# A change to a kernel

A Trainium2 kernel in raw Bass. Each change is traced through the code before it is run; then its result is given, and at the end why.

## The inputs

From the reference program:

~~~python
kernel_name = 'mk_adaln_d1_jaxref_r8_f7d8bc'
~~~

The reference program's inputs, by name, type and shape:

~~~text
L0_attn_x: float32 [16, 512, 128]
L0_attn_Win: float32 [128, 256]
L0_attn_bin_: float32 [256]
L0_attn_Bp: float32 [256, 16]
L0_attn_Cp: float32 [16, 256]
L0_attn_Dp: float32 [256]
L0_attn_Wout: float32 [256, 128]
L0_attn_bout: float32 [128]
L0_ffn_Wr: float32 [128, 8]
L0_ffn_br: float32 [8]
L0_ffn_W1: float32 [8, 128, 512]
L0_ffn_b1: float32 [8, 512]
L0_ffn_g1: float32 [8, 512]
L0_ffn_be1: float32 [8, 512]
L0_ffn_W2: float32 [8, 512, 128]
L0_ffn_b2: float32 [8, 128]
L0_ffn_g2: float32 [8, 128]
L0_ffn_be2: float32 [8, 128]
L0_c: float32 [16, 128]
L0_wmod: float32 [128, 768]
~~~

## The kernel

This version passes the check below. Parts that the changes do not touch are left out, as marked.

~~~python
from contextlib import ExitStack
import concourse.bass as bass
from concourse import mybir
def adaln_ssm_moe_kernel(nc, x_in, win_in, bin_in, bp_in, cp_in, dp_in, wout_in, bout_in, wr_in, br_in,
                         w1_in, b1_in, g1_in, be1_in, w2_in, b2_in, g2_in, be2_in, c_in, wmod_in, out):
    F32, F32R, BF16 = mybir.dt.float32, mybir.dt.float32r, mybir.dt.bfloat16
    I32, U32 = mybir.dt.int32, mybir.dt.uint32
    ALU = mybir.AluOpType
    ACT = mybir.ActivationFunctionType
    AX = mybir.AxisListType.X
    B, L, D = x_in.shape
    P = 128
    J = L // P
    T = B * L
    NT = T // P
    DI, NS = bp_in.shape
    CI = DI // P
    E, _, F = w1_in.shape
    CF = F // P
    TOPK = 2
    EPS = 1e-5
    DECAY = 0.9
    REGION = T + P
    EXPERT_TILES = TOPK * NT + E - 1
    SPARE = E * REGION
    NSPARE = EXPERT_TILES - TOPK * NT
    ROW = D + 2
    NOWHERE = 65536.0
# ... lines 29 to 31 left out
    rows_d = nc.dram_tensor("expert_rows", (SPARE + NSPARE * P, ROW), F32, kind="Internal").ap()
    results_d = nc.dram_tensor("expert_results", (TOPK * T, D), F32, kind="Internal").ap()
    results_v = results_d.rearrange("(n p k) d -> p n (k d)", p=P, k=TOPK)
    sums_d = nc.dram_tensor("column_sums", (2, E, D), F32, kind="Internal").ap()
    gates_d = nc.dram_tensor("gate_b_rows", (1, B * D), F32, kind="Internal").ap()
    with ExitStack() as ctx:
        def sb(name, shape, dt=F32):
            return ctx.enter_context(nc.sbuf_tensor(name, shape, dt))
        def sem(name):
            return ctx.enter_context(nc.semaphore(name))
        bank = [ctx.enter_context(nc.psum_tensor(f"bank{n}", [P, 512], F32)) for n in range(8)]
        X = sb("X", [P, NT, D])
        W1hi = sb("W1hi", [P, E, F], F32R)
        W1lo = sb("W1lo", [P, E, F], F32R)
        W2 = sb("W2", [P, E * CF, D])
# ... lines 47 to 49 left out
        gb_rows = sb("gb_rows", [P, B, D])
# ... lines 51 to 74 left out
        g1r = sb("g1r", [E * CF, P])
        be1r = sb("be1r", [E * CF, P])
        g1T = sb("g1T", [P, E * CF])
        be1_g1m = sb("be1_g1m", [P, E * CF, 2])
        means = gb_rows
        b2_rows = c2[0:2, :, :]
        w2_sums = means[0:2, 0:E, :]
        b1f = sb("b1f", [E, F])
        b1hi = sb("b1hi", [E, F], F32R)
        b1lo = sb("b1lo", [E, F], F32R)
        b1_parts = sb("b1_parts", [2, E, F], F32R)
        onesr = sb("onesr", [2, P], F32R)
        onesf = sb("onesf", [2, P])
        offs = sb("offs", [P, P], I32)
        ident = sb("ident", [P, P])
        before = sb("before", [P, P], BF16)
# ... lines 91 to 139 left out
        w1_raw = [t[:].rearrange("p e i -> p (e i)")[:, 0:W1E * F].rearrange("p (e f) -> p e f", e=W1E)
                  for t in (past, hop)]
# ... lines 142 to 147 left out
        SLOTS = 4
# ... lines 149 to 166 left out
        Y_SLOTS = 8
# ... lines 168 to 173 left out
        XL = B // 2
# ... lines 175 to 178 left out
        w2_loaded, gains_loaded, rows_loaded = (
            sem("w2_loaded"), sem("gains_loaded"), sem("rows_loaded"))
        b2_loaded = sem("b2_loaded")
        w1hi_ready, w1lo_ready = sem("w1hi_ready"), sem("w1lo_ready")
        spare_stored = sem("spare_stored")
        pool_consts = sem("pool_consts")
        dve_setup, act_setup, pe_setup = sem("dve_setup"), sem("act_setup"), sem("pe_setup")
# ... lines 186 to 200 left out
        sums_done, sums_copied, sums_stored, sums_loaded, w2_ready = (
            sem("sums_done"), sem("sums_copied"), sem("sums_stored"), sem("sums_loaded"), sem("w2_ready"))
# ... lines 203 to 217 left out
        PER = 16 * J * TOPK
        def on(i, n):
            return not isinstance(i, int) or 0 <= i < n
        FIRST1, LOOP1, LAST1 = -2, (6, B - 2), B + 2
        TURN = 8
        FIRST2, LOOP2, LAST2 = -1, (8, (EXPERT_TILES - 2) // TURN * TURN), EXPERT_TILES + 5
        assert B % 2 == 0 and E == B // 2
        def norms(s):
            return slice(0 if on(s - 1, EXPERT_TILES) else 1, 2 if on(s - 4, EXPERT_TILES) else 1)
        def run(engine, step, first, loop, last):
            for s in range(first, loop[0]):
                step(s, s % 2, s // 2)
            with engine.Fori(loop[0] // 2, loop[1] // 2) as pair:
                step(pair * 2, 0, pair)
                step(pair * 2 + 1, 1, pair)
            for s in range(loop[1], last + 1):
                step(s, s % 2, s // 2)
        def run_tiles(engine, step, name=None, experts=None, oldest=0):
            def load(start, count):
                if experts is None:
                    return None
                _, values = nc.values_load_multi_w_load_instructions(
                    experts[0:1, bass.ds(start + -oldest % 4, count)], engines=(name,), min_val=0, max_val=E - 1,
                    skip_runtime_bounds_check_because="a count of experts, cut off at E - 1")
                return values
            def peeled(begin, end):
                start = max(begin + oldest, 0)
                loaded = load(start, min(end + oldest + 2, EXPERT_TILES) - start)
                for s in range(begin, end):
                    step(s, s % TURN, lambda k: loaded[s + k - start])
            peeled(FIRST2, LOOP2[0])
            with engine.Fori(LOOP2[0] // TURN, LOOP2[1] // TURN) as turn:
                loaded = load(turn * TURN + oldest, TURN + 2)
                for n in range(TURN):
                    step(turn * TURN + n, n, lambda k: loaded[k - oldest + n])
            peeled(LOOP2[1], LAST2 + 1)
        def wide(ap):
            return ap.rearrange("p (o d) -> p o d", o=1)
        def tiles(b):
            return bass.ds(b * J, J)
        @block.sync
        def _(sp):
            sp.dma_start(c_sb[:], c_in).then_inc(mod_loaded, 16)
            sp.dma_start(wmod[:], wmod_in).then_inc(mod_loaded, 16)
            NX = NT // XL
            sp.dma_start(X[:, 0:NX, :], x_v[:, 0:NX, :]).then_inc(x_loaded[0], 16)
            sp.dma_start(g1r[:], g1_in.rearrange("e (c p) -> (e c) p", p=P)).then_inc(gains_loaded, 16)
            sp.dma_start(be1r[:], be1_in.rearrange("e (c p) -> (e c) p", p=P)).then_inc(gains_loaded, 16)
            sp.dma_start(b1f[:], b1_in).then_inc(gains_loaded, 16)
            sp.dma_start(W2[:], w2_in.rearrange("e (c p) d -> p (e c) d", p=P)).then_inc(w2_loaded, 16)
            sp.dma_start(win[:], win_in).then_inc(small_loaded, 16)
            sp.dma_start(wout[:], wout_in.rearrange("(c p) d -> p c d", p=P)).then_inc(small_loaded, 16)
            sp.dma_start(bp[:], bp_in.rearrange("(c p) s -> p c s", p=P)).then_inc(small_loaded, 16)
            sp.dma_start(cp[:], cp_in).then_inc(small_loaded, 16)
            sp.dma_start(bcol[:], bin_in.rearrange("(c p) -> p c", p=P), allow_slow_non_contiguous=True).then_inc(small_loaded, 16)
            sp.dma_start(dcol[:], dp_in.rearrange("(c p) -> p c", p=P), allow_slow_non_contiguous=True).then_inc(small_loaded, 16)
            sp.dma_start(boutc[:], bout_in.rearrange("(p o) -> p o", o=1), allow_slow_non_contiguous=True).then_inc(small_loaded, 16)
            sp.dma_start(wr[:], wr_in).then_inc(small_loaded, 16)
            sp.dma_start(br[:], br_in.rearrange("(o e) -> o e", o=1).broadcast_to([P, E])).then_inc(small_loaded, 16)
            sp.dma_start(X[:, NX:2 * NX, :], x_v[:, NX:2 * NX, :]).then_inc(x_loaded[1], 16)
            def on_every_partition(src):
                return src.rearrange("(o e) d -> o e d", o=1).broadcast_to([P, E, D])
            def load_w1(n):
                if n >= 2:
                    sp.wait_ge(w1lo_ready, n - 1)
                sp.dma_start(w1_raw[n % 2], w1_in[n * W1E:(n + 1) * W1E].rearrange("e p f -> p e f")).then_inc(w1_loaded[n % 2], 16)
            load_w1(0)
            load_w1(1)
# ... lines 286 to 292 left out
            sp.dma_start(be2[:], on_every_partition(be2_in)).then_inc(rows_loaded, 16)
            sp.wait_ge(dve_setup, SETUP_GB)
            sp.dma_start(gates_d.rearrange("o (b d) -> (o b) d", b=B), gb_raw[:]).then_inc(gb_stored, 16)
            sp.wait_ge(sums_copied, 1)
            sp.dma_start(sums_d, w2_sums).then_inc(sums_stored, 16)
            sp.wait_ge(sums_stored, 16)
            for to, row in ((c2[:], 0), (means[:, 0:E, :], 1)):
                sp.dma_start(to, sums_d[row:row + 1].broadcast_to([P, E, D])).then_inc(sums_loaded, 16)
            sp.wait_ge(dve_setup, SETUP_END)
            sp.wait_ge(act_setup, 2)
            sp.dma_start(b1_parts[0:1, :, :].bitcast(F32), b1hi[:].bitcast(F32)).then_inc(b1_stored, 16)
            sp.dma_start(b1_parts[1:2, :, :].bitcast(F32), b1lo[:].bitcast(F32)).then_inc(b1_stored, 16)
            sp.wait_ge(dve_setup, SETUP_PADDING)
            for n in range(NSPARE):
                sp.dma_start(rows_d[SPARE + n * P:SPARE + (n + 1) * P, :], padding[:]).then_inc(spare_stored, 16)
            sp.wait_ge(table_step, 1)
            for e in range(E):
                n = sp.value_load(cnt_i[0:1, e:e + 1], min_val=0, max_val=T)
                sp.dma_start(rows_d[bass.ds(n + e * REGION, P), :], padding[:]).then_inc(padding_stored, 16)
            sp.wait_ge(table_ready, 1)
            starts = [sp.value_load(tile_row[0:1, n:n + 1], min_val=0, max_val=SPARE + (NSPARE - 1) * P) for n in range(SLOTS)]
# ... lines 314 to 317 left out
            def load_rows(i, n, start):
                sp.dma_start(hrow[n], rows_d[bass.ds(start, P), :]).then_inc(hrow_loaded[n], 16)
            def first_row(i):
                return sp.value_load(tile_row[0:1, bass.ds(i, 1)], min_val=0, max_val=SPARE + (NSPARE - 1) * P)
            def load_next(i, n):
                start = first_row(i)
                sp.wait_ge(t3_done, i - 3)
                sp.wait_ge(targets_ready, i - 3)
                load_rows(i, n, start)
            for n in range(SLOTS):
                load_rows(n, n, starts[n])
            sp.wait_ge(gb_stored, 16)
            sp.wait_ge(w2_ready, 1)
            sp.dma_start(gb_rows[:], gates_d.rearrange("o (b d) -> o b d", b=B).broadcast_to([P, B, D])).then_inc(gb_loaded, 16)
            with sp.Fori(1, EXPERT_TILES // SLOTS) as turn:
                for n in range(SLOTS):
                    load_next(turn * SLOTS + n, n)
            for i in range(EXPERT_TILES // SLOTS * SLOTS, EXPERT_TILES):
                load_next(i, i % SLOTS)
            for q in range(2):
                sp.wait_ge(results_stored[q], 16 * ((EXPERT_TILES + 1 - q) // 2))
            def load_results(b, n):
                sp.dma_start(y01[n], results_v[:, tiles(b), :]).then_inc(y01_loaded[n], 16)
            def store_out(b):
                sp.wait_ge(o_ready, b + 1)
                sp.dma_start(out_v[:, tiles(b), :], X[:, tiles(b), :]).then_inc(out_stored, 16)
# ... lines 344 to 355 left out
        def _(pool):
            nc.gpsimd.iota(offs[:], pattern=[[1, P]], base=0, channel_multiplier=-1).then_inc(pool_consts, 1)
            nc.gpsimd.iota(iota_ei[:], pattern=[[1, E]], base=0, channel_multiplier=0).then_inc(pool_consts, 1)
            nc.gpsimd.iota(token_i[:], pattern=[[TOPK * P, NT]], base=0, channel_multiplier=TOPK).then_inc(pool_consts, 1)
            nc.gpsimd.iota(it_i[:], pattern=[[1, EXPERT_TILES]], base=0, channel_multiplier=0).then_inc(pool_consts, 1)
            nc.gpsimd.memset(decay[:], DECAY).then_inc(pool_consts, 1)
            nc.gpsimd.memset(ones[:], 1.0).then_inc(pool_consts, 1)
            nc.gpsimd.memset(b2_rows, 0.0).then_inc(pool_consts, 1)
            pool.wait_ge(pool_consts, 7)
            for n in range(E // W1E):
                part = slice(n * W1E, (n + 1) * W1E)
                pool.wait_ge(w1_loaded[n % 2], n // 2 * 16 + 16)
                nc.gpsimd.tensor_copy(W1hi[:, part, :], w1_raw[n % 2]).then_inc(w1hi_ready, 1)
                pool.wait_ge(w1hi_ready, n + 1)
                nc.gpsimd.tensor_tensor(W1lo[:, part, :], w1_raw[n % 2], W1hi[:, part, :], ALU.subtract).then_inc(w1lo_ready, 1)
            def store_rows(b, q):
                pool.wait_ge(rows_ready, b + 1)
                pool.wait_ge(ids_ready, b + 1)
                pool.wait_ge(slot_ready, b + 1)
                pool.nop(nofuse=True)
                for j in range(J):
                    for k in range(TOPK):
                        nc.gpsimd.indirect_dma_start(
                            out=rows_d, out_offset=bass.IndirectOffsetOnAxis(ap=slot[q][:, j, k:k + 1], axis=0),
                            in_=rows[q][:, j, :], in_offset=None).then_inc(rows_stored[q], 16)
            with pool.Fori(0, B - 1, 2) as b:
                for q in range(2):
                    store_rows(b + q, q)
            def store_results(i, n, first, expert):
                q = n % 2
                pool.wait_ge(targets_ready, i + 1)
                if not first:
                    pool.wait_ge(results_stored[q], (i - q) * 8)
                nc.gpsimd.tensor_copy(target[q][:], targets[:, bass.ds(i, 1)]).then_inc(target_ready, 1)
                pool.wait_ge(vs_ready, i + 1)
                nc.gpsimd.tensor_tensor(wide(y[q][:]), wide(vs[q]), be2[:, bass.ds(expert, 1), :], ALU.add).then_inc(y_ready, 1)
                pool.wait_ge(target_ready, i + 1)
                pool.wait_ge(y_ready, i + 1)
                pool.nop(nofuse=True)
                nc.gpsimd.indirect_dma_start(
                    out=results_d, out_offset=bass.IndirectOffsetOnAxis(ap=target[q][:], axis=0),
                    in_=y[q][:], in_offset=None, bounds_check=TOPK * T - 1, oob_is_err=False,
                ).then_inc(results_stored[q], 16)
            pool.wait_ge(rows_loaded, 32)
            pool.wait_ge(table_ready, 1)
            def turn_of_results(turn, count, first):
                _, expert = nc.values_load_multi_w_load_instructions(
                    pool_experts[0:1, bass.ds(turn * TURN, count)], engines=(mybir.EngineType.Pool,), min_val=0,
                    max_val=E - 1, skip_runtime_bounds_check_because="a count of experts, cut off at E - 1")
                for n in range(count):
                    store_results(turn * TURN + n, n, first and n < 2, expert[n])
            turn_of_results(0, TURN, True)
            with pool.Fori(1, EXPERT_TILES // TURN) as turn:
                turn_of_results(turn, TURN, False)
            turn_of_results(EXPERT_TILES // TURN, EXPERT_TILES % TURN, False)
            with pool.Fori(0, B // 2) as pair:
                for q in range(2):
                    b = pair * 2 + q
                    pool.wait_ge(ygb_ready, b + 1)
                    nc.gpsimd.tensor_tensor(X[:, tiles(b), :], ygb[q][:], X[:, tiles(b), :], ALU.add).then_inc(o_ready, 1)
        @block.scalar
        def _(act):
            act.wait_ge(mod_loaded, 32)
            nc.scalar.activation(c_act[:], c_sb[:], ACT.Silu).then_inc(act_setup, 1)
            act.wait_ge(gains_loaded, 48)
            act.wait_ge(dve_setup, SETUP_PADDING)
            nc.scalar.activation(b1hi[:], b1f[:], ACT.Copy).then_inc(act_setup, 1)
            nc.scalar.activation(onesr[:], onesf[:], ACT.Copy).then_inc(act_setup, 1)
            def normalise(b, dst, x_tiles, rs_, nm_, ready):
                for j in range(J):
                    ins = nc.scalar.activation(dst[:, j:j + 1, :], X[:, bass.ds(b * J + j, 1), :], ACT.Identity,
                                               bias=nm_[:, x_tiles + j:x_tiles + j + 1],
                                               scale=rs_[:, x_tiles + j:x_tiles + j + 1])
                ins.then_inc(ready, 1)
            def mixer_step(s, q, e):
                if on(s - 2, B):
                    act.wait_ge(nm_ready, s + 2)
                    normalise(s - 2, n2[q], 0, rs[1 - q], nm[1 - q], n2_ready)
                if on(s, B):
                    act.wait_ge(xi0_done, s + 1)
                    nc.scalar.activation(xi[q][:, 0, :], bank[1][:], ACT.Silu, bias=bcol[:, 0:1]).then_inc(xi0_ready, 1)
                    act.wait_ge(xi1_done, s + 1)
                    nc.scalar.activation(xi[q][:, 1, :], bank[2][:], ACT.Silu, bias=bcol[:, 1:2]).then_inc(xi1_ready, 1)
                if on(s - 2, B):
                    act.wait_ge(t2_done, s - 1)
                    nc.scalar.activation(h2T[q][:], bank[6][:], ACT.Identity, bias=mod[:, 3, bass.ds(s - 2, 1)],
                                         scale=mod[:, 4, bass.ds(s - 2, 1)]).then_inc(h2T_ready, 1)
                if on(s + 1, B):
                    act.wait_ge(nm_ready, s + 2)
                    normalise(s + 1, n1[1 - q], J, rs[1 - q], nm[1 - q], n1_ready)
                if on(s, B):
                    act.wait_ge(u_done, s + 1)
                    nc.scalar.activation(skip[q][:], bank[4][:], ACT.Identity, bias=ga_bout[:, bass.ds(s, 1)],
                                         scale=mod[:, 2, bass.ds(s, 1)]).then_inc(skip_ready, 1)
                if isinstance(s, int) and s == -1:
                    act.wait_ge(dve_setup, SETUP_END)
                if on(s + 1, B):
                    act.wait_ge(t1_done, s + 2)
                    nc.scalar.activation(h1T[1 - q][:], bank[0][:], ACT.Identity, bias=mod[:, 0, bass.ds(s + 1, 1)],
                                         scale=mod[:, 1, bass.ds(s + 1, 1)]).then_inc(h1T_ready, 1)
                if on(s - 2, B):
                    act.wait_ge(back_done, s - 1)
                    if on(s - 4, B):
                        act.wait_ge(rows_stored[q], (s - 2 - q) * (PER // 2))
                    nc.scalar.activation(rows[q][:, :, 0:D], bank[6][:].rearrange("p (j d) -> p j d", j=J),
                                         ACT.Copy).then_inc(rows_ready, 1)
            run(act, mixer_step, FIRST1, LOOP1, LAST1)
            act.wait_ge(ids_ready, B)
            nc.scalar.activation(gate[:, 0, :], lead[:], ACT.Sigmoid)
            nc.scalar.activation(gate[:, 1, :], lead[:], ACT.Sigmoid, scale=-1.0).then_inc(gate_ready, 1)
            nc.scalar.activation(root_of_eps[:], eps[:], ACT.Sqrt)
            def expert_step(s, n, _):
                q = n % 2
                if on(s + 1, EXPERT_TILES):
                    act.wait_ge(t3_done, s + 2)
                    nc.scalar.activation(h3hi[1 - q][:], bank[7 - q][:, 0:P], ACT.Copy).then_inc(h3hi_ready, 1)
                if on(s, EXPERT_TILES):
                    act.wait_ge(h_done, s + 1)
                    nc.scalar.activation(r[q][:], bank[1 + q][:], ACT.Relu).then_inc(r_ready, 1)
                if on(s - 3, EXPERT_TILES):
                    act.wait_ge(v0_ready, s - 2)
                    if on(s - 5, EXPERT_TILES):
                        act.wait_ge(vg_ready, s - 4)
                    nc.scalar.activation(v[1 - q][:], v0[1 - q], ACT.Relu).then_inc(v_ready, 1)
                if on(s - 1, EXPERT_TILES):
                    act.wait_ge(tr_done, s)
                    nc.scalar.activation(rT[1 - q][:], bank[3 * q][:], ACT.Copy).then_inc(rT_ready, 1)
                if on(s - 6, EXPERT_TILES):
                    act.wait_ge(vg_ready, s - 5)
                    act.wait_ge(rse_ready, s - 2)
                    if on(s - 8, EXPERT_TILES):
                        act.wait_ge(y_ready, s - 7)
                    nc.scalar.activation(vs[q], vg[q][:], ACT.Copy, scale=rse[q][:, 1:2]).then_inc(vs_ready, 1)
                if on(s - 1, EXPERT_TILES) or on(s - 4, EXPERT_TILES):
                    both = norms(s)
                    act.wait_ge(mve_ready, s)
                    nc.scalar.activation(sde[q][:, both], mve[q][:, both, 1], ACT.Sqrt, bias=eps[:]).then_inc(sde_ready, 1)
            run_tiles(act, expert_step)
            def gate_first(b, n, loaded, first):
                q = n % 2
                act.wait_ge(y01_loaded[n], loaded)
                if not first:
                    act.wait_ge(ysum_ready, b - 1)
                for j in range(J):
                    ins = nc.scalar.activation(y0g[q][:, j, :], y01[n][:, j, 0:D], ACT.Copy,
                                               scale=gate[:, 0, bass.ds(b * J + j, 1)])
                ins.then_inc(y0g_ready, 1)
# ... lines 503 to 508 left out
        def _(dve):
            vec = nc.vector
            done = [0]
            def mark(ins):
                ins.then_inc(dve_setup, 1)
                done[0] += 1
# ... lines 515 to 525 left out
            mark(vec.memset(padding[:], 0.0))
            dve.wait_ge(dve_setup, 1)
            mark(vec.memset(padding[:, D:D + 1], NOWHERE))
            assert done[0] == SETUP_PADDING
            dve.wait_ge(pe_setup, 1)
            mark(vec.tensor_copy(cT[:], bank[0][:, 0:B]))
            assert done[0] == SETUP_CT
            dve.wait_ge(pe_setup, 2)
            m = bank[1][:, 0:5 * B].rearrange("p (m b) -> p m b", m=5)
            vec.tensor_copy(mod[:, 0, :], m[:, 0, :])
# ... lines 536 to 539 left out
            mark(vec.tensor_scalar(gb_sign[:], bank[2][0:B, 0:D], 0.0, 2.0, ALU.is_ge, ALU.mult))
            dve.wait_ge(dve_setup, 4)
            vec.tensor_scalar(mod_sign[:], mod_sign[:], -1.0, None, ALU.add)
            mark(vec.tensor_scalar(gb_sign[:], gb_sign[:], -1.0, None, ALU.add))
            dve.wait_ge(dve_setup, 5)
            vec.tensor_tensor(mod_abs[:], mod_sign[:], m[:, 2, :], ALU.mult)
            mark(vec.tensor_tensor(gb_abs[:], gb_sign[:], bank[2][0:B, 0:D], ALU.mult))
            dve.wait_ge(dve_setup, 6)
            vec.scalar_tensor_tensor(mod[:, 2, :], mod_abs[:], 0.25, mod_sign[:], ALU.max, ALU.mult)
            mark(vec.scalar_tensor_tensor(gb_raw[:], gb_abs[:], 0.25, gb_sign[:], ALU.max, ALU.mult))
            assert done[0] == SETUP_GB
            dve.wait_ge(pe_setup, 3)
            vec.tensor_copy(g1T[:], bank[4][:, 0:E * CF])
            vec.tensor_scalar(be1_g1m[:, :, 1], bank[4][:, 0:E * CF], 1.0 / F, None, ALU.mult)
            mark(vec.tensor_copy(be1_g1m[:, :, 0], bank[4][:, E * CF:2 * E * CF]))
            assert done[0] == SETUP_SUMS
            dve.wait_ge(act_setup, 2)
            mark(vec.tensor_tensor(b1lo[:], b1f[:], b1hi[:], ALU.subtract))
            def mixer_step(s, q, e):
                p = 1 - q
                both = slice(0 if on(s - 1, B) else J, 2 * J if on(s + 2, B) else J)
                a, b, c = s - 1, s + 2, s - 3
                any_norm = on(a, B) or on(b, B)
                if on(a, B):
# ... lines 564 to 625 left out
                def square(n):
                    if any_norm:
                        dve.wait_ge(newton[n - 1][2] if n else guess_ready, s + 3)
                        vec.tensor_tensor(sq[q][:, both], rs[q][:, both], rs[q][:, both], ALU.mult).then_inc(newton[n][0], 1)
                def times_v(n):
                    if any_norm:
                        dve.wait_ge(newton[n][0], s + 3)
                        vec.scalar_tensor_tensor(hv[q][:, both], sq[q][:, both], -0.5, ve[q][:, both], ALU.mult,
                                                 ALU.mult).then_inc(newton[n][1], 1)
                def refine(n):
                    if any_norm:
                        dve.wait_ge(newton[n][1], s + 3)
                        vec.scalar_tensor_tensor(rs[q][:, both], hv[q][:, both], 1.5, rs[q][:, both], ALU.add,
                                                 ALU.mult).then_inc(newton[n][2], 1)
# ... lines 640 to 684 left out
                times_v(2)
                refine(2)
                if any_norm:
                    dve.wait_ge(newton[2][2], s + 3)
                    vec.scalar_tensor_tensor(nm[q][:, both], mv[q][:, both, 0], -1.0, rs[q][:, both], ALU.mult,
                                             ALU.mult).then_inc(nm_ready, 1)
                if isinstance(s, int) and s == 0:
                    dve.wait_ge(sums_done, 1)
                    dve.wait_ge(b2_loaded, 16)
                    for half in range(2):
                        part = slice(half * E // 2, (half + 1) * E // 2)
                        ins = vec.tensor_tensor(w2_sums[:, part, :], bank[6 + half][0:2, :].rearrange("k (e d) -> k e d", d=D),
                                                b2_rows[:, part, :], ALU.add)
                    ins.then_inc(sums_copied, 1)
            mixer_step(FIRST1, 0, FIRST1 // 2)
            dve.wait_ge(dve_setup, 7)
            dve.wait_ge(small_loaded, 16 * 9)
            vec.tensor_scalar(ga_bout[:], mod[:, 2, :], boutc[:], None, ALU.mult)
            dve.wait_ge(pe_setup, 4)
            mark(vec.tensor_tensor(cpT[:], bank[3][:, 0:CI * NS].rearrange("p (c s) -> p c s", c=CI), bp[:], ALU.mult))
            dve.wait_ge(dve_setup, 10)
            mark(vec.tensor_reduce(ccol[:], cpT[:], axis=AX, op=ALU.add))
            dve.wait_ge(dve_setup, 11)
            for ch in range(CI):
                vec.tensor_scalar(wz[:, ch, :], wout[:, ch, :], ccol[:, ch:ch + 1], None, ALU.mult)
                ins = vec.tensor_scalar(wu[:, ch, :], wout[:, ch, :], dcol[:, ch:ch + 1], None, ALU.mult)
            mark(ins)
            assert done[0] == SETUP_END
            run(dve, mixer_step, FIRST1 + 1, LOOP1, LAST1)
            ticks = [0]
            def link(ins):
                ins.then_inc(table_step, 1)
                ticks[0] += 1
                dve.wait_ge(table_step, ticks[0])
            dve.wait_ge(count_done, 1)
# ... lines 720 to 725 left out
            link(vec.tensor_tensor_scan(ends[:], ones_e[:], nt_f[:], 0.0, ALU.mult, ALU.add))
            dve.wait_ge(w1lo_ready, E // W1E)
            for e in range(E):
                vec.tensor_scalar(past[:, e, :], it_f[:], ends[:, e:e + 1], None, ALU.is_ge)
# ... lines 730 to 732 left out
            link(vec.tensor_reduce(tile_hop[:], hop[:].rearrange("p e i -> p i e"), axis=AX, op=ALU.add))
            vec.tensor_scalar(pe_experts[:, 2:2 + EXPERT_TILES], tile_e[:], float(E - 1), None, ALU.min)
            vec.tensor_scalar(pool_experts[:], tile_e[:], float(E - 1), None, ALU.min)
            vec.tensor_scalar(dve_experts[:, 1:1 + EXPERT_TILES], tile_e[:], float(E - 1), None, ALU.min)
            vec.scalar_tensor_tensor(tile_row[:], it_f[:], float(P), tile_hop[:], ALU.mult, ALU.add).then_inc(table_ready, 1)
            dve.wait_ge(table_ready, 1)
            dve.wait_ge(sums_loaded, 32)
            for n in range(E * CF):
                ins = vec.scalar_tensor_tensor(W2[:, n, :], W2[:, n, :], g1T[:, n:n + 1], means[:, n // CF, :],
                                               ALU.mult, ALU.subtract)
            ins.then_inc(w2_ready, 1)
            dve.wait_ge(rows_loaded, 32)
            def target_of(i, n):
                dve.wait_ge(hrow_loaded[n], (i + SLOTS - n) * 4)
                vec.scalar_tensor_tensor(targets[:, bass.ds(i, 1)], hrow[n][:, D + 1:D + 2], tile_e[:, bass.ds(i, 1)],
                                         hrow[n][:, D:D + 1], ALU.not_equal, ALU.add).then_inc(targets_ready, 1)
            def expert_step(s, n, expert):
                q, p = n % 2, 1 - n % 2
                if on(s - 3, EXPERT_TILES):
# ... lines 752 to 754 left out
                    vec.scalar_tensor_tensor(wide(v0[p]), wide(bank[4 + p][:, 0:D]), rse[q][:, 0:1],
                                             c2[:, bass.ds(e3, 1), :], ALU.mult, ALU.add).then_inc(v0_ready, 1)
                if on(s - 2, EXPERT_TILES) or on(s - 5, EXPERT_TILES):
                    both = norms(s - 1)
# ... lines 759 to 762 left out
                if on(s - 5, EXPERT_TILES):
                    e = expert(-5)
                    vec.scalar_tensor_tensor(wide(vg[p][:]), wide(v[p][:]), mve[p][:, 1, 0:1], g2[:, bass.ds(e, 1), :],
                                             ALU.subtract, ALU.mult).then_inc(vg_ready, 1)
                if on(s + 1, EXPERT_TILES):
                    dve.wait_ge(h3hi_ready, s + 2)
                    vec.tensor_tensor(h3lo[p][:], bank[6 + p][:, 0:P], h3hi[p][:], ALU.subtract).then_inc(h3lo_ready, 1)
                if on(s - 4, EXPERT_TILES):
                    dve.wait_ge(v_ready, s - 3)
# ... lines 772 to 792 left out
            def sums(b, n, first):
                q = n % 2
                dve.wait_ge(y0g_ready, b + 1)
                for j in range(J):
                    ins = vec.scalar_tensor_tensor(ysum[q][:, j, :], y01[n][:, j, D:2 * D], gate[:, 1, bass.ds(b * J + j, 1)],
                                                   y0g[q][:, j, :], ALU.mult, ALU.add)
                ins.then_inc(ysum_ready, 1)
                dve.wait_ge(ysum_ready, b + 1)
                if not first:
                    dve.wait_ge(o_ready, b - 1)
                vec.tensor_tensor(ygb[q][:], ysum[q][:], gb_rows[:, bass.ds(b, 1), :].broadcast_to([P, J, D]),
                                  ALU.mult).then_inc(ygb_ready, 1)
# ... lines 805 to 810 left out
        def _(pe):
            mm, tr = nc.tensor.matmul, nc.tensor.transpose
            pe.wait_ge(dve_setup, SETUP_PADDING)
            pe.wait_ge(act_setup, 1)
            tr(bank[0][:, 0:B], c_act[:], ident[0:B, 0:B]).then_inc(pe_setup, 1)
            pe.wait_ge(dve_setup, SETUP_CT)
            for n in range(5):
                mm(bank[1][:, n * B:(n + 1) * B], wmod[:, n * D:(n + 1) * D], cT[:], start=True, stop=True)
            mm(bank[2][0:B, 0:D], cT[:], wmod[:, 5 * D:6 * D], start=True, stop=True).then_inc(pe_setup, 1)
            pe.wait_ge(gains_loaded, 48)
            tr(bank[4][:, 0:E * CF], g1r[:], ident[0:E * CF, 0:E * CF])
            tr(bank[4][:, E * CF:2 * E * CF], be1r[:], ident[0:E * CF, 0:E * CF]).then_inc(pe_setup, 1)
            pe.wait_ge(small_loaded, 16 * 9)
            for ch in range(CI):
                ins = tr(bank[3][:, ch * NS:(ch + 1) * NS], cp[:, ch * P:(ch + 1) * P], ident[0:NS, 0:NS])
            ins.then_inc(pe_setup, 1)
            pe.wait_ge(dve_setup, SETUP_SUMS)
            pe.wait_ge(w2_loaded, 16)
            for e in range(E):
                for ch in range(CF):
                    ins = mm(bank[6 + 2 * e // E][0:2, e * D % 512:e * D % 512 + D], be1_g1m[:, e * CF + ch, :],
                             W2[:, e * CF + ch, :], start=(ch == 0), stop=(ch == CF - 1))
            ins.then_inc(sums_done, 1)
            pe.wait_ge(dve_setup, SETUP_END)
            def transpose_batch(to, of):
                for j in range(J):
                    ins = tr(bank[to][:, j * P:(j + 1) * P], of(j), ident[:])
                return ins
            def mixer_step(s, q, e):
                p = 1 - q
                if on(s, B):
                    pe.wait_ge(h1T_ready, s + 1)
                    mm(bank[1][:], win[:, 0:P], h1T[q][:], start=True, stop=True).then_inc(xi0_done, 1)
                    mm(bank[2][:], win[:, P:2 * P], h1T[q][:], start=True, stop=True).then_inc(xi1_done, 1)
                if on(s - 1, B):
                    pe.wait_ge(mix_ready, s)
                    transpose_batch(5, lambda j: mixT[p][:, j * P:(j + 1) * P]).then_inc(mix_done, 1)
                if on(s - 2, B):
                    if isinstance(s, int) and s == 2:
                        pe.wait_ge(sums_copied, 1)
                    pe.wait_ge(n2_ready, s - 1)
                    if on(s - 3, B):
                        pe.wait_ge(rows_ready, s - 2)
                    transpose_batch(6, lambda j: n2[q][:, j, :]).then_inc(t2_done, 1)
                if on(s - 3, B):
                    acc = bank[7][:, J * E:2 * J * E].rearrange("p (j e) -> p j e", j=J)
                    pe.wait_ge(hots_ready, s - 2)
                    mm(acc, before[:], hots[p][:], start=True, stop=False)
                    for j in range(J - 1):
                        mm(acc[:, j + 1:J, :], ones[:], hots[p][:, j:j + 1, :].broadcast_to([P, J - 1 - j, E]),
                           start=False, stop=False)
                    if on(s - 4, B):
                        pe.wait_ge(carry_ready, s - 3)
                    mm(acc, ones[:], carry[:].rearrange("p (o e) -> p o e", o=1).broadcast_to([P, J, E]),
                       start=False, stop=True).then_inc(rank_done, 1)
                if on(s, B):
                    pe.wait_ge(xi0_ready, s + 1)
                    mm(bank[3][:], wz[:, 0, :], xi[q][:, 0, :], start=True, stop=False)
                    pe.wait_ge(xi1_ready, s + 1)
                    mm(bank[3][:], wz[:, 1, :], xi[q][:, 1, :], start=False, stop=True).then_inc(z_done, 1)
                    mm(bank[4][:], wu[:, 0, :], xi[q][:, 0, :], start=True, stop=False)
                    mm(bank[4][:], wu[:, 1, :], xi[q][:, 1, :], start=False, stop=True).then_inc(u_done, 1)
                if on(s + 1, B):
                    pe.wait_ge(n1_ready, s + 2)
                    transpose_batch(0, lambda j: n1[p][:, j, :]).then_inc(t1_done, 1)
                if on(s - 2, B):
                    pe.wait_ge(h2T_ready, s - 1)
                    if on(s - 3, B):
                        pe.wait_ge(place_ready, s - 2)
                    for j in range(J):
                        ins = mm(bank[7][:, j * E:(j + 1) * E], h2T[q][:, j * P:(j + 1) * P], wr[:], start=True, stop=True)
                    ins.then_inc(logit_done, 1)
                    transpose_batch(6, lambda j: h2T[q][:, j * P:(j + 1) * P]).then_inc(back_done, 1)
            run(pe, mixer_step, FIRST1, LOOP1, LAST1)
            pe.wait_ge(carry_ready, B)
            pe.wait_ge(place_ready, B)
            mm(bank[7][:, 0:E], ones[:], carry[:], start=True, stop=True).then_inc(count_done, 1)
            pe.wait_ge(w2_ready, 1)
            pe.wait_ge(w1lo_ready, E // W1E)
            pe.wait_ge(b1_stored, 32)
            pe.wait_ge(table_ready, 1)
            def expert_step(s, n, expert):
                q, p = n % 2, 1 - n % 2
                if on(s + 1, EXPERT_TILES):
                    row_slot = (n + 1) % SLOTS
                    pe.wait_ge(hrow_loaded[row_slot], (s + 1 + SLOTS - row_slot) * 4)
                    tr(bank[6 + p][:, 0:P], hrow[row_slot][:, 0:D], ident[:]).then_inc(t3_done, 1)
                if on(s, EXPERT_TILES):
                    e = expert(0)
# ... lines 900 to 905 left out
                    mm(h, h3hi[q][:], W1lo[:, bass.ds(e, 1), :], start=False, stop=False)
                    mm(h, h3lo[q][:], W1hi[:, bass.ds(e, 1), :], start=False, stop=True).then_inc(h_done, 1)
                if on(s - 1, EXPERT_TILES):
                    pe.wait_ge(r_ready, s)
# ... lines 910 to 917 left out
                        pe.wait_ge(v0_ready, s - 3)
                    for ch in range(CF):
                        ins = mm(acc, rT[q][:, ch * P:(ch + 1) * P], W2[:, bass.ds(e2 * CF + ch, 1), :],
                                 start=(ch == 0), stop=(ch == CF - 1))
                    ins.then_inc(y_done, 1)
            run_tiles(pe, expert_step, mybir.EngineType.PE, pe_experts, -2)
SETUP_PADDING, SETUP_CT, SETUP_GB, SETUP_SUMS, SETUP_END = 2, 3, 7, 8, 12
_INS = ['L0_attn_x', 'L0_attn_Win', 'L0_attn_bin_', 'L0_attn_Bp', 'L0_attn_Cp', 'L0_attn_Dp', 'L0_attn_Wout',
        'L0_attn_bout', 'L0_ffn_Wr', 'L0_ffn_br', 'L0_ffn_W1', 'L0_ffn_b1', 'L0_ffn_g1', 'L0_ffn_be1', 'L0_ffn_W2',
        'L0_ffn_b2', 'L0_ffn_g2', 'L0_ffn_be2', 'L0_c', 'L0_wmod']
def kernel(**inputs):
    import numpy as _np
    import concourse.bacc as _bacc
# ... lines 931 to 933 left out
    for name in _INS:
        a = _np.ascontiguousarray(inputs[name])
        arrays[f"in_{name}"] = a
        args.append(nc.dram_tensor(f"in_{name}", a.shape, mybir.dt.from_np(a.dtype), kind="ExternalInput").ap())
    shape = tuple(inputs['L0_attn_x'].shape)
    args.append(nc.dram_tensor("out_x", shape, mybir.dt.float32, kind="ExternalOutput").ap())
# ... lines 940 to 943 left out
~~~

## The check

Each version is built for the chip and then run in the instruction-level simulator with its race detector on. The run must end, and the outputs must be finite and agree with the reference within bounds. A version can fail by a data race, a semaphore race, a deadlock, NaN or inf, wrong values, a read of memory that it has not written, or a refusal by the build. The simulator fills memory that was never written with NaN and refuses most reads of bytes that still belong to an earlier tile.

## Change 1, to the kernel above

~~~diff
--- before.py
+++ after.py
@@ -261,10 +261,6 @@
             sp.dma_start(wmod[:], wmod_in).then_inc(mod_loaded, 16)
             NX = NT // XL
             sp.dma_start(X[:, 0:NX, :], x_v[:, 0:NX, :]).then_inc(x_loaded[0], 16)
-            sp.dma_start(g1r[:], g1_in.rearrange("e (c p) -> (e c) p", p=P)).then_inc(gains_loaded, 16)
-            sp.dma_start(be1r[:], be1_in.rearrange("e (c p) -> (e c) p", p=P)).then_inc(gains_loaded, 16)
-            sp.dma_start(b1f[:], b1_in).then_inc(gains_loaded, 16)
-            sp.dma_start(W2[:], w2_in.rearrange("e (c p) d -> p (e c) d", p=P)).then_inc(w2_loaded, 16)
             sp.dma_start(win[:], win_in).then_inc(small_loaded, 16)
             sp.dma_start(wout[:], wout_in.rearrange("(c p) d -> p c d", p=P)).then_inc(small_loaded, 16)
             sp.dma_start(bp[:], bp_in.rearrange("(c p) s -> p c s", p=P)).then_inc(small_loaded, 16)
@@ -274,7 +270,11 @@
             sp.dma_start(boutc[:], bout_in.rearrange("(p o) -> p o", o=1), allow_slow_non_contiguous=True).then_inc(small_loaded, 16)
             sp.dma_start(wr[:], wr_in).then_inc(small_loaded, 16)
             sp.dma_start(br[:], br_in.rearrange("(o e) -> o e", o=1).broadcast_to([P, E])).then_inc(small_loaded, 16)
+            sp.dma_start(g1r[:], g1_in.rearrange("e (c p) -> (e c) p", p=P)).then_inc(gains_loaded, 16)
+            sp.dma_start(be1r[:], be1_in.rearrange("e (c p) -> (e c) p", p=P)).then_inc(gains_loaded, 16)
+            sp.dma_start(b1f[:], b1_in).then_inc(gains_loaded, 16)
             sp.dma_start(X[:, NX:2 * NX, :], x_v[:, NX:2 * NX, :]).then_inc(x_loaded[1], 16)
+            sp.dma_start(W2[:], w2_in.rearrange("e (c p) d -> p (e c) d", p=P)).then_inc(w2_loaded, 16)
             def on_every_partition(src):
                 return src.rearrange("(o e) d -> o e d", o=1).broadcast_to([P, E, D])
             def load_w1(n):
@@ -327,7 +327,7 @@
             for n in range(SLOTS):
                 load_rows(n, n, starts[n])
             sp.wait_ge(gb_stored, 16)
-            sp.wait_ge(w2_ready, 1)
+            sp.wait_ge(w2_ready, B)
             sp.dma_start(gb_rows[:], gates_d.rearrange("o (b d) -> o b d", b=B).broadcast_to([P, B, D])).then_inc(gb_loaded, 16)
             with sp.Fori(1, EXPERT_TILES // SLOTS) as turn:
                 for n in range(SLOTS):
@@ -365,9 +365,16 @@
             for n in range(E // W1E):
                 part = slice(n * W1E, (n + 1) * W1E)
                 pool.wait_ge(w1_loaded[n % 2], n // 2 * 16 + 16)
-                nc.gpsimd.tensor_copy(W1hi[:, part, :], w1_raw[n % 2]).then_inc(w1hi_ready, 1)
-                pool.wait_ge(w1hi_ready, n + 1)
-                nc.gpsimd.tensor_tensor(W1lo[:, part, :], w1_raw[n % 2], W1hi[:, part, :], ALU.subtract).then_inc(w1lo_ready, 1)
+                PIECES = 4
+                width = F // PIECES
+                for m in range(PIECES):
+                    cut = slice(m * width, (m + 1) * width)
+                    nc.gpsimd.tensor_copy(W1hi[:, part, cut], w1_raw[n % 2][:, :, cut]).then_inc(w1hi_ready, 1)
+                for m in range(PIECES):
+                    cut = slice(m * width, (m + 1) * width)
+                    pool.wait_ge(w1hi_ready, n * PIECES + m + 1)
+                    ins = nc.gpsimd.tensor_tensor(W1lo[:, part, cut], w1_raw[n % 2][:, :, cut], W1hi[:, part, cut], ALU.subtract)
+                ins.then_inc(w1lo_ready, 1)
             def store_rows(b, q):
                 pool.wait_ge(rows_ready, b + 1)
                 pool.wait_ge(ids_ready, b + 1)
@@ -417,10 +424,11 @@
         def _(act):
             act.wait_ge(mod_loaded, 32)
             nc.scalar.activation(c_act[:], c_sb[:], ACT.Silu).then_inc(act_setup, 1)
-            act.wait_ge(gains_loaded, 48)
-            act.wait_ge(dve_setup, SETUP_PADDING)
-            nc.scalar.activation(b1hi[:], b1f[:], ACT.Copy).then_inc(act_setup, 1)
-            nc.scalar.activation(onesr[:], onesf[:], ACT.Copy).then_inc(act_setup, 1)
+            def split_b1():
+                act.wait_ge(gains_loaded, 48)
+                act.wait_ge(dve_setup, SETUP_PADDING)
+                nc.scalar.activation(b1hi[:], b1f[:], ACT.Copy).then_inc(act_setup, 1)
+                nc.scalar.activation(onesr[:], onesf[:], ACT.Copy).then_inc(act_setup, 1)
             def normalise(b, dst, x_tiles, rs_, nm_, ready):
                 for j in range(J):
                     ins = nc.scalar.activation(dst[:, j:j + 1, :], X[:, bass.ds(b * J + j, 1), :], ACT.Identity,
@@ -448,7 +456,7 @@
                     nc.scalar.activation(skip[q][:], bank[4][:], ACT.Identity, bias=ga_bout[:, bass.ds(s, 1)],
                                          scale=mod[:, 2, bass.ds(s, 1)]).then_inc(skip_ready, 1)
                 if isinstance(s, int) and s == -1:
-                    act.wait_ge(dve_setup, SETUP_END)
+                    act.wait_ge(dve_setup, SETUP_GB)
                 if on(s + 1, B):
                     act.wait_ge(t1_done, s + 2)
                     nc.scalar.activation(h1T[1 - q][:], bank[0][:], ACT.Identity, bias=mod[:, 0, bass.ds(s + 1, 1)],
@@ -459,6 +467,8 @@
                         act.wait_ge(rows_stored[q], (s - 2 - q) * (PER // 2))
                     nc.scalar.activation(rows[q][:, :, 0:D], bank[6][:].rearrange("p (j d) -> p j d", j=J),
                                          ACT.Copy).then_inc(rows_ready, 1)
+                if isinstance(s, int) and s == -1:
+                    split_b1()
             run(act, mixer_step, FIRST1, LOOP1, LAST1)
             act.wait_ge(ids_ready, B)
             nc.scalar.activation(gate[:, 0, :], lead[:], ACT.Sigmoid)
@@ -548,13 +558,15 @@
             vec.scalar_tensor_tensor(mod[:, 2, :], mod_abs[:], 0.25, mod_sign[:], ALU.max, ALU.mult)
             mark(vec.scalar_tensor_tensor(gb_raw[:], gb_abs[:], 0.25, gb_sign[:], ALU.max, ALU.mult))
             assert done[0] == SETUP_GB
-            dve.wait_ge(pe_setup, 3)
-            vec.tensor_copy(g1T[:], bank[4][:, 0:E * CF])
-            vec.tensor_scalar(be1_g1m[:, :, 1], bank[4][:, 0:E * CF], 1.0 / F, None, ALU.mult)
-            mark(vec.tensor_copy(be1_g1m[:, :, 0], bank[4][:, E * CF:2 * E * CF]))
-            assert done[0] == SETUP_SUMS
-            dve.wait_ge(act_setup, 2)
-            mark(vec.tensor_tensor(b1lo[:], b1f[:], b1hi[:], ALU.subtract))
+            def gains_setup():
+                dve.wait_ge(pe_setup, 4)
+                vec.tensor_copy(g1T[:], bank[5][:, 0:E * CF])
+                vec.tensor_scalar(be1_g1m[:, :, 1], bank[5][:, 0:E * CF], 1.0 / F, None, ALU.mult)
+                mark(vec.tensor_copy(be1_g1m[:, :, 0], bank[5][:, E * CF:2 * E * CF]))
+                assert done[0] == SETUP_SUMS
+                dve.wait_ge(act_setup, 2)
+                mark(vec.tensor_tensor(b1lo[:], b1f[:], b1hi[:], ALU.subtract))
+                assert done[0] == SETUP_END
             def mixer_step(s, q, e):
                 p = 1 - q
                 both = slice(0 if on(s - 1, B) else J, 2 * J if on(s + 2, B) else J)
@@ -688,7 +700,15 @@
                     dve.wait_ge(newton[2][2], s + 3)
                     vec.scalar_tensor_tensor(nm[q][:, both], mv[q][:, both, 0], -1.0, rs[q][:, both], ALU.mult,
                                              ALU.mult).then_inc(nm_ready, 1)
-                if isinstance(s, int) and s == 0:
+                if on(s - 3, B):
+                    if isinstance(s, int) and s == 3:
+                        dve.wait_ge(sums_loaded, 32)
+                    for m in range(2):
+                        n = (s - 3) * 2 + m
+                        ins = vec.scalar_tensor_tensor(W2[:, bass.ds(n, 1), :], W2[:, bass.ds(n, 1), :], g1T[:, bass.ds(n, 1)],
+                                                       means[:, bass.ds(e, 1), :], ALU.mult, ALU.subtract)
+                    ins.then_inc(w2_ready, 1)
+                if isinstance(s, int) and s == 1:
                     dve.wait_ge(sums_done, 1)
                     dve.wait_ge(b2_loaded, 16)
                     for half in range(2):
@@ -697,20 +717,22 @@
                                                 b2_rows[:, part, :], ALU.add)
                     ins.then_inc(sums_copied, 1)
             mixer_step(FIRST1, 0, FIRST1 // 2)
-            dve.wait_ge(dve_setup, 7)
+            dve.wait_ge(dve_setup, SETUP_GB)
             dve.wait_ge(small_loaded, 16 * 9)
             vec.tensor_scalar(ga_bout[:], mod[:, 2, :], boutc[:], None, ALU.mult)
-            dve.wait_ge(pe_setup, 4)
+            dve.wait_ge(pe_setup, 3)
             mark(vec.tensor_tensor(cpT[:], bank[3][:, 0:CI * NS].rearrange("p (c s) -> p c s", c=CI), bp[:], ALU.mult))
-            dve.wait_ge(dve_setup, 10)
+            dve.wait_ge(dve_setup, SETUP_GB + 1)
             mark(vec.tensor_reduce(ccol[:], cpT[:], axis=AX, op=ALU.add))
-            dve.wait_ge(dve_setup, 11)
+            dve.wait_ge(dve_setup, SETUP_GB + 2)
             for ch in range(CI):
                 vec.tensor_scalar(wz[:, ch, :], wout[:, ch, :], ccol[:, ch:ch + 1], None, ALU.mult)
                 ins = vec.tensor_scalar(wu[:, ch, :], wout[:, ch, :], dcol[:, ch:ch + 1], None, ALU.mult)
             mark(ins)
-            assert done[0] == SETUP_END
-            run(dve, mixer_step, FIRST1 + 1, LOOP1, LAST1)
+            assert done[0] == SETUP_MIX
+            mixer_step(FIRST1 + 1, 1, (FIRST1 + 1) // 2)
+            gains_setup()
+            run(dve, mixer_step, FIRST1 + 2, LOOP1, LAST1)
             ticks = [0]
             def link(ins):
                 ins.then_inc(table_step, 1)
@@ -736,11 +758,6 @@
             vec.tensor_scalar(dve_experts[:, 1:1 + EXPERT_TILES], tile_e[:], float(E - 1), None, ALU.min)
             vec.scalar_tensor_tensor(tile_row[:], it_f[:], float(P), tile_hop[:], ALU.mult, ALU.add).then_inc(table_ready, 1)
             dve.wait_ge(table_ready, 1)
-            dve.wait_ge(sums_loaded, 32)
-            for n in range(E * CF):
-                ins = vec.scalar_tensor_tensor(W2[:, n, :], W2[:, n, :], g1T[:, n:n + 1], means[:, n // CF, :],
-                                               ALU.mult, ALU.subtract)
-            ins.then_inc(w2_ready, 1)
             dve.wait_ge(rows_loaded, 32)
             def target_of(i, n):
                 dve.wait_ge(hrow_loaded[n], (i + SLOTS - n) * 4)
@@ -817,21 +834,23 @@
             for n in range(5):
                 mm(bank[1][:, n * B:(n + 1) * B], wmod[:, n * D:(n + 1) * D], cT[:], start=True, stop=True)
             mm(bank[2][0:B, 0:D], cT[:], wmod[:, 5 * D:6 * D], start=True, stop=True).then_inc(pe_setup, 1)
-            pe.wait_ge(gains_loaded, 48)
-            tr(bank[4][:, 0:E * CF], g1r[:], ident[0:E * CF, 0:E * CF])
-            tr(bank[4][:, E * CF:2 * E * CF], be1r[:], ident[0:E * CF, 0:E * CF]).then_inc(pe_setup, 1)
             pe.wait_ge(small_loaded, 16 * 9)
             for ch in range(CI):
                 ins = tr(bank[3][:, ch * NS:(ch + 1) * NS], cp[:, ch * P:(ch + 1) * P], ident[0:NS, 0:NS])
             ins.then_inc(pe_setup, 1)
-            pe.wait_ge(dve_setup, SETUP_SUMS)
-            pe.wait_ge(w2_loaded, 16)
-            for e in range(E):
-                for ch in range(CF):
-                    ins = mm(bank[6 + 2 * e // E][0:2, e * D % 512:e * D % 512 + D], be1_g1m[:, e * CF + ch, :],
-                             W2[:, e * CF + ch, :], start=(ch == 0), stop=(ch == CF - 1))
-            ins.then_inc(sums_done, 1)
-            pe.wait_ge(dve_setup, SETUP_END)
+            def gains():
+                pe.wait_ge(gains_loaded, 48)
+                tr(bank[5][:, 0:E * CF], g1r[:], ident[0:E * CF, 0:E * CF])
+                tr(bank[5][:, E * CF:2 * E * CF], be1r[:], ident[0:E * CF, 0:E * CF]).then_inc(pe_setup, 1)
+            def sums_of(experts):
+                pe.wait_ge(dve_setup, SETUP_SUMS)
+                pe.wait_ge(w2_loaded, 16)
+                for e in experts:
+                    for ch in range(CF):
+                        ins = mm(bank[6 + 2 * e // E][0:2, e * D % 512:e * D % 512 + D], be1_g1m[:, e * CF + ch, :],
+                                 W2[:, e * CF + ch, :], start=(ch == 0), stop=(ch == CF - 1))
+                if e == E - 1:
+                    ins.then_inc(sums_done, 1)
             def transpose_batch(to, of):
                 for j in range(J):
                     ins = tr(bank[to][:, j * P:(j + 1) * P], of(j), ident[:])
@@ -863,6 +882,8 @@
                         pe.wait_ge(carry_ready, s - 3)
                     mm(acc, ones[:], carry[:].rearrange("p (o e) -> p o e", o=1).broadcast_to([P, J, E]),
                        start=False, stop=True).then_inc(rank_done, 1)
+                if isinstance(s, int) and s == 0:
+                    pe.wait_ge(dve_setup, SETUP_MIX)
                 if on(s, B):
                     pe.wait_ge(xi0_ready, s + 1)
                     mm(bank[3][:], wz[:, 0, :], xi[q][:, 0, :], start=True, stop=False)
@@ -881,11 +902,17 @@
                         ins = mm(bank[7][:, j * E:(j + 1) * E], h2T[q][:, j * P:(j + 1) * P], wr[:], start=True, stop=True)
                     ins.then_inc(logit_done, 1)
                     transpose_batch(6, lambda j: h2T[q][:, j * P:(j + 1) * P]).then_inc(back_done, 1)
+                if isinstance(s, int) and s == -1:
+                    gains()
+                if isinstance(s, int) and s == 0:
+                    sums_of(range(E // 2))
+                if isinstance(s, int) and s == 1:
+                    sums_of(range(E // 2, E))
             run(pe, mixer_step, FIRST1, LOOP1, LAST1)
             pe.wait_ge(carry_ready, B)
             pe.wait_ge(place_ready, B)
             mm(bank[7][:, 0:E], ones[:], carry[:], start=True, stop=True).then_inc(count_done, 1)
-            pe.wait_ge(w2_ready, 1)
+            pe.wait_ge(w2_ready, B)
             pe.wait_ge(w1lo_ready, E // W1E)
             pe.wait_ge(b1_stored, 32)
             pe.wait_ge(table_ready, 1)
@@ -921,7 +948,7 @@
                                  start=(ch == 0), stop=(ch == CF - 1))
                     ins.then_inc(y_done, 1)
             run_tiles(pe, expert_step, mybir.EngineType.PE, pe_experts, -2)
-SETUP_PADDING, SETUP_CT, SETUP_GB, SETUP_SUMS, SETUP_END = 2, 3, 7, 8, 12
+SETUP_PADDING, SETUP_CT, SETUP_GB, SETUP_MIX, SETUP_SUMS, SETUP_END = 2, 3, 7, 10, 11, 12
 _INS = ['L0_attn_x', 'L0_attn_Win', 'L0_attn_bin_', 'L0_attn_Bp', 'L0_attn_Cp', 'L0_attn_Dp', 'L0_attn_Wout',
         'L0_attn_bout', 'L0_ffn_Wr', 'L0_ffn_br', 'L0_ffn_W1', 'L0_ffn_b1', 'L0_ffn_g1', 'L0_ffn_be1', 'L0_ffn_W2',
         'L0_ffn_b2', 'L0_ffn_g2', 'L0_ffn_be2', 'L0_c', 'L0_wmod']
~~~

### Trace

1. The diff, in order.
   - sync: the `g1r`, `be1r`, `b1f` loads (`gains_loaded`) move after the `small_loaded` loads, and `W2` (`w2_loaded`) moves after the second load of `X`.
   - sync: the `gb_rows` load waits for `w2_ready` at B instead of 1.
   - pool: the W1 split goes in four column pieces. `w1hi_ready` rises 4 per part, `w1lo_ready` still 1.
   - scalar: `b1hi` and `onesr` move to the end of step -1, and the wait before the first `h1T` falls to SETUP_GB.
   - vector: `gains_setup` reads bank 5 and runs after step -1. The sums copy moves from step 0 to 1. The W2 scaling moves into `mixer_step` at `on(s - 3, B)`, two blocks per step.
   - tensor: gain transposes go to bank 5 at the end of step -1, sums at the ends of steps 0 and 1, with a SETUP_MIX wait inside step 0 and a `w2_ready` wait at B.
   - constants: MIX 10, SUMS 11, END 12.

2. Sizes. The sums use `bank[6 + 2 * e // E]` at column `e * D % 512`, and `ident` serves D columns, so D = 128. Four experts per bank over two banks gives E = 8. `E == B // 2` gives B = 16, hence LOOP1 = (6, 14) and LAST1 = 18. The two blocks per step cover 2B = 32 = E * CF, so CF = 4 and F = 512.

3. Do the setup counts agree? GB = 7, `cpT` 8, `ccol` 9, `wz`/`wu` 10 = MIX, the bank 5 copies 11 = SUMS, `b1lo` 12 = END. The waits at GB + 1 and GB + 2 follow marks 8 and 9. On `pe_setup`, the `cp` transposes are now 3 and the gains 4, and vector waits for 3 and then 4. They agree.

4. Can the new start deadlock?
   - Vector step -2 raises `nm_ready` to 1. Scalar step -1 normalises, and tensor step -1 transposes and raises `t1_done`.
   - Tensor then runs `gains()`, so `pe_setup` is 4. Scalar writes `h1T` after SETUP_GB, then runs `split_b1`, so `act_setup` is 2 and then 3.
   - Vector, after step -1, meets 4 and 2 and goes on.
   - Tensor step 0 needs MIX and later SUMS. Both come from vector instructions that do not need tensor step 0.
   - Vector waits for `sums_done` only after raising `nm_ready` in step 1. Tensor's step 1 needs `nm_ready` from step 0 and `mix_ready` from vector's step 1, whose tail wait comes last.
   
   No cycle shows in the printed lines.

5. Do banks collide?
   - Bank 5: vector reads it before mark 11. Tensor waits for 11 at the end of step 0 and first writes bank 5 again at step 1.
   - Bank 3: `cpT` reads it at mark 8, and tensor waits for 10 before its first `z` matmul.
   - Banks 1 and 2: vector's setup reads end by mark 7. Scalar waits for 7 before `h1T`, and tensor waits for `h1T_ready`.
   - Banks 6 and 7: the sums fill experts 0 to 3 in bank 6 at step 0 and 4 to 7 in bank 7 at step 1. Tensor at step 2 waits for `sums_copied`.
   
   Each group is opened and finished before the next, on disjoint columns. The Trainium skill's PSUM page says that `start`'s clearing affects bits and not data, so finished sums stay.

6. Pool pieces. For part n, the four copies raise `w1hi_ready` to 4n + 4, and subtraction m waits for 4n + m + 1. The last subtraction raises `w1lo_ready` once, which keeps E // W1E as the total. The cores work on their own partitions in order, and the completion of the last piece needs all eight. The raw buffer is reused only after that count. This closes.

7. Data for the moved scaling. `sums_loaded` at 32 follows `sums_stored`, `sums_copied` and `sums_done`, which follow tensor's waits for SUMS and `w2_loaded`. So `g1T`, `W2` and tensor's reads of W2 are ordered before vector's writes. Increments of `w2_ready` occur for s = 3 to 18, sixteen in all. B is reached exactly, and `gb_rows` is overwritten only then. The order is sound.

8. Which expert's mean goes with which block? The removed code used `means[:, n // CF, :]`. The new one uses
   `n = (s - 3) * 2 + m` and `means[:, bass.ds(e, 1), :]`.
   `run` passes `step(s, s % 2, s // 2)`, or `pair` in the loop, so e = s // 2.
   - s = 3: n = 0, 1, expert 0, but e = 1.
   - s = 4: n = 2, 3, expert 0, but e = 2.
   - s = 7: n = 8, 9, expert 2, but e = 3.
   - s = 10: n = 14, 15, expert 3, but e = 5.
   - s = 16: n = 26, 27, expert 6, but e = 8.
   - s = 18: n = 30, 31, expert 7, but e = 9.
   
   The index is too high by 1 on odd steps and by 2 on even ones. Two stretches of vector's `mixer_step` are left out, and whether they rebind `e` is not visible. The printed signature and calls give s // 2.

9. What lies at `means[:, 8]` and `means[:, 9]`? `means = gb_rows` has shape [P, 16, D], so the access stays inside the tensor. The loads fill only `means[:, 0:E, :]`, rows 0 to 7, and `w2_sums` also lies in those rows. Rows 8 to 15 are first written by the `gb_rows` DMA, which waits for `w2_ready` at 16, after step 18. At steps 16, 17 and 18 vector therefore subtracts bytes that no printed line has written. Those are NaN in the simulator, and they go into W2 blocks 26 to 31, of experts 6 and 7. Tensor multiplies those blocks for any tile of these experts.

10. Weighing. The ordering, banks and counts close. The mean index does not: from step 3 on it picks a wrong but finite row, which is silent, and from step 16 it takes unwritten rows whose NaN lands in W2 on every schedule. The forecast is a failure by NaN. A rebinding of `e` in the lines left out is the remaining way to a pass.

Verdict before the run: it produces NaN or inf (chance of passing: 24 in 100).

### Result

The version read memory that it had not written, or went out of bounds.

~~~text
RuntimeError: Attempt to read data for sbuf tensor gb_rows (id: 13) accessed memory that's uninitialized
~~~

## Trying a fix

Steps 8 and 9 found it. The message's `gb_rows` is the tensor behind `means`; rows 8 and 9, first read at s = 16 and s = 18, are the unwritten bytes. The repair must supply n // CF, which is e - 1 on odd steps and e - 2 on even ones.

~~~diff
--- before.py
+++ after.py
@@ -707,5 +707,5 @@
                         n = (s - 3) * 2 + m
                         ins = vec.scalar_tensor_tensor(W2[:, bass.ds(n, 1), :], W2[:, bass.ds(n, 1), :], g1T[:, bass.ds(n, 1)],
-                                                       means[:, bass.ds(e, 1), :], ALU.mult, ALU.subtract)
+                                                       means[:, bass.ds(e - 2 + q, 1), :], ALU.mult, ALU.subtract)
                     ins.then_inc(w2_ready, 1)
                 if isinstance(s, int) and s == 1:
~~~

With q = s % 2, the index runs 0, 0, 1, 1 up to 7, 7 for s = 3 to 18, matching the blocks' experts and staying within the loaded rows. No count, wait or allocation changes. The remaining risks are a rebinding of `e` in left-out lines and a later fault that the early stop hid; the printed orders argue against the latter, so a pass is likely. Chance of passing: 88 in 100.

The patched version passed the check.

The pass confirms that `e` reaches the read as `s // 2` and that the patched index keeps it in filled rows. It does not prove the moved waits on a chip, where the patched version was not run. The patch cures the fault, adds no order and gives up no part of the change. Indexing by `n // CF` at the same read would also mend the integer steps; inside the loop, `n` is an expression.

## Why change 1 failed

The deciding rule is the check's stated one: a version can fail by a read of memory that it has not written, and the simulator refuses such a read by a vector operand like `means` here. Before the change, `means[:, n // CF, :]` in a loop of Python integers tied each block to its own expert, so only filled rows were read.

The code settles the chip: it would subtract other experts' means, then leftover bytes, so results would be harmed (not run).

The trace in hindsight. Steps 8 and 9 decided it: the index arithmetic and the unwritten rows recount correctly, and the cause is the real one. The manner of failure was missed.

Step 10 is false in "a failure by NaN" and "NaN lands in W2 on every schedule": the simulator refuses the read of unwritten `gb_rows` itself, before any product reaches `W2`. Step 9 is false for the same reason where it says that the NaN values "go into W2 blocks 26 to 31" and that tensor multiplies those blocks. Step 9 had the fact needed, that no printed line has written those bytes.

Step 8 left open whether left-out lines of vector's `mixer_step` rebind `e`; the message and the pass of the one-line repair bear out `s // 2`. The patched version keeps the moved waits, banks and counts, and the check found no fault in them.

To carry over. When a loop is spread over pipeline steps that lag by an offset, recompute each index from the lagged step at odd, even and last steps instead of reusing the step's own pair index unchanged, and check which rows have been written by then.
